# Loading the first attention operand groups during the projection stage, with the operand semaphores shared by both stages

A Trainium2 kernel in raw Bass, reviewed for correctness before it was run.

## The reference

~~~python
import numpy as np
import jax
import jax.numpy as jnp
def _softmax(x, axis=-1):
    return jax.nn.softmax(x, axis=axis)
def _gelu(x):
    return jax.nn.gelu(x, approximate=True)
def _silu(x):
    return jax.nn.silu(x)
def _sigmoid(x):
    return jax.nn.sigmoid(x)
def _layernorm(x, axis=-1, eps=1e-05):
    m = jnp.mean(x, axis=axis, keepdims=True)
    v = jnp.var(x, axis=axis, keepdims=True)
    return (x - m) / jnp.sqrt(v + eps)
def _scatter_add(tgt, idx, src, axis=0):
    return tgt.at[idx].add(src)
def _segment_sum(src, seg, n):
    return jax.ops.segment_sum(src, seg, n)
kernel_name = 'mk_seq_preln_d1_jaxref_r8_926a77'
def setup_inputs(seed: int=0):
    np.random.seed(seed)
    _w = jnp.asarray
    def _L0_attn_setup():
        import jax, jax.numpy as jnp
        import numpy as np
        HIDDEN = 256
        HEADS = 32
        HEAD_DIM = HIDDEN // HEADS
        MAX_POS = 64
        TABLE = 2 * MAX_POS - 1
        def _rel_bias(rel_pos, seq_len):
            pos = jnp.arange(seq_len)
            rel = pos[None, :] - pos[:, None] + (MAX_POS - 1)
            rel = jnp.clip(rel, 0, TABLE - 1)
            return rel_pos[rel].mean(axis=-1)
        key = jax.random.key(seed)
        k = jax.random.split(key, 6)
        B, S = (16, 64)
        return {'hidden_states': jax.random.normal(k[0], (B, S, HIDDEN), dtype=jnp.float32), 'wq': jax.random.normal(k[1], (HIDDEN, HIDDEN), dtype=jnp.float32) * 0.02, 'wk': jax.random.normal(k[2], (HIDDEN, HIDDEN), dtype=jnp.float32) * 0.02, 'wv': jax.random.normal(k[3], (HIDDEN, HIDDEN), dtype=jnp.float32) * 0.02, 'wo': jax.random.normal(k[4], (HIDDEN, HIDDEN), dtype=jnp.float32) * 0.02, 'rel_pos': jax.random.normal(k[5], (TABLE, HEAD_DIM), dtype=jnp.float32)}
    _L0_attn_in = _L0_attn_setup()
    def _L0_ffn_setup():
        import jax, jax.numpy as jnp
        import numpy as np
        GROUP_SIZE = 64
        def ternary_quant(w_fp32, g=GROUP_SIZE):
            w = w_fp32.astype(jnp.bfloat16)
            w_g = w.reshape(-1, g)
            scale = jnp.clip(jnp.mean(jnp.abs(w_g), axis=-1, keepdims=True), 1e-08, None)
            q = jnp.clip(jnp.round(w_g / scale), -1, 1)
            w_hat = (q * scale).reshape(w.shape)
            return w + jax.lax.stop_gradient(w_hat - w)
        def rms_norm(x):
            eps = jnp.finfo(x.dtype).eps.astype(jnp.float32)
            xf = x.astype(jnp.float32)
            inv = jax.lax.rsqrt(jnp.mean(xf * xf, axis=-1, keepdims=True) + eps)
            return (xf * inv).astype(x.dtype)
        key = jax.random.key(seed)
        k1, k2, k3 = jax.random.split(key, 3)
        B, S, D = (2, 256, 256)
        H = 4 * D
        x = jax.random.normal(k1, (B, S, D), dtype=jnp.float32).astype(jnp.bfloat16)
        w_gate_up = jax.random.normal(k2, (2 * H, D), dtype=jnp.float32) * 0.02
        w_proj = jax.random.normal(k3, (D, H), dtype=jnp.float32) * 0.02
        return {'x': x, 'w_gate_up': w_gate_up, 'w_proj': w_proj}
    _L0_ffn_in = _L0_ffn_setup()
    _d = {'L0_attn_hidden_states': _L0_attn_in['hidden_states'], 'L0_attn_wq': _L0_attn_in['wq'], 'L0_attn_wk': _L0_attn_in['wk'], 'L0_attn_wv': _L0_attn_in['wv'], 'L0_attn_wo': _L0_attn_in['wo'], 'L0_attn_rel_pos': _L0_attn_in['rel_pos'], 'L0_ffn_w_gate_up': _L0_ffn_in['w_gate_up'], 'L0_ffn_w_proj': _L0_ffn_in['w_proj']}
    _x0 = _d['L0_attn_hidden_states']
    _d['L0_attn_hidden_states'] = jax.random.normal(jax.random.fold_in(jax.random.key(seed), 1), (8, 512, 256), dtype=_x0.dtype)
    del _x0
    return _d
def reference(L0_attn_hidden_states, L0_attn_wq, L0_attn_wk, L0_attn_wv, L0_attn_wo, L0_attn_rel_pos, L0_ffn_w_gate_up, L0_ffn_w_proj):
    def _L0_attn_ref(hidden_states, wq, wk, wv, wo, rel_pos):
        import jax, jax.numpy as jnp
        import numpy as np
        HIDDEN = 256
        HEADS = 32
        HEAD_DIM = HIDDEN // HEADS
        MAX_POS = 64
        TABLE = 2 * MAX_POS - 1
        def _rel_bias(rel_pos, seq_len):
            pos = jnp.arange(seq_len)
            rel = pos[None, :] - pos[:, None] + (MAX_POS - 1)
            rel = jnp.clip(rel, 0, TABLE - 1)
            return rel_pos[rel].mean(axis=-1)
        B, S, _ = hidden_states.shape
        scale = jnp.sqrt(jnp.float32(HEAD_DIM))
        q = (hidden_states @ wq.T).reshape(B, S, HEADS, HEAD_DIM).transpose(0, 2, 1, 3)
        k = (hidden_states @ wk.T).reshape(B, S, HEADS, HEAD_DIM).transpose(0, 2, 1, 3)
        v = (hidden_states @ wv.T).reshape(B, S, HEADS, HEAD_DIM).transpose(0, 2, 1, 3)
        scores = jnp.einsum('bhqd,bhkd->bhqk', q, k) / scale
        scores = scores + _rel_bias(rel_pos, S)[None, None]
        attn = jax.nn.softmax(scores, axis=-1)
        ctx = jnp.einsum('bhqk,bhkd->bhqd', attn, v)
        ctx = ctx.transpose(0, 2, 1, 3).reshape(B, S, HIDDEN)
        return ctx @ wo.T
    def _L0_ffn_ref(x, w_gate_up, w_proj):
        import jax, jax.numpy as jnp
        import numpy as np
        GROUP_SIZE = 64
        def ternary_quant(w_fp32, g=GROUP_SIZE):
            w = w_fp32.astype(jnp.bfloat16)
            w_g = w.reshape(-1, g)
            scale = jnp.clip(jnp.mean(jnp.abs(w_g), axis=-1, keepdims=True), 1e-08, None)
            q = jnp.clip(jnp.round(w_g / scale), -1, 1)
            w_hat = (q * scale).reshape(w.shape)
            return w + jax.lax.stop_gradient(w_hat - w)
        def rms_norm(x):
            eps = jnp.finfo(x.dtype).eps.astype(jnp.float32)
            xf = x.astype(jnp.float32)
            inv = jax.lax.rsqrt(jnp.mean(xf * xf, axis=-1, keepdims=True) + eps)
            return (xf * inv).astype(x.dtype)
        wq_gu = ternary_quant(w_gate_up)
        gu = jnp.einsum('bsd,hd->bsh', x, wq_gu)
        gate, up = jnp.split(gu, 2, axis=-1)
        h = jax.nn.silu(gate) * up
        hn = rms_norm(h)
        wq_p = ternary_quant(w_proj)
        return jnp.einsum('bsh,dh->bsd', hn, wq_p)
    x = L0_attn_hidden_states
    x = x + _L0_attn_ref(_layernorm(x, axis=-1), L0_attn_wq, L0_attn_wk, L0_attn_wv, L0_attn_wo, L0_attn_rel_pos)
    x = x + _L0_ffn_ref(_layernorm(x, axis=-1), L0_ffn_w_gate_up, L0_ffn_w_proj)
    return x
_drawn_inputs = setup_inputs
def setup_inputs(seed=0):
    import zlib
    import numpy as np
    out = dict(_drawn_inputs(seed))
    spreads = {}
    factors = {'L0_attn_wq': 8.0,
     'L0_attn_wk': 8.0,
     'L0_attn_wv': 8.0,
     'L0_attn_wo': 8.0,
     'L0_attn_rel_pos': 8.0}
    for name, (base, spread) in spreads.items():
        noise = np.random.default_rng([zlib.crc32(name.encode()), seed]).standard_normal(out[name].shape)
        drawn = base * np.exp(spread * noise) if base else spread * noise
        out[name] = jnp.asarray(drawn.astype(out[name].dtype))
    for name, factor in factors.items():
        out[name] = (out[name] * factor).astype(out[name].dtype)
    return out
~~~

## The kernel before

This version passed the check below.

Parts that the change does not touch are left out, as marked.

~~~python
import concourse.bass as bass
from concourse import mybir
from contextlib import ExitStack
F32 = mybir.dt.float32
BF16 = mybir.dt.bfloat16
F16 = mybir.dt.float16
ALU = mybir.AluOpType
ACT = mybir.ActivationFunctionType
AX = mybir.AxisListType
P = 128
B, S, D = 8, 512, 256
H, HD = 32, 8
T = S // P
C = D // P
GH = 4
GB = H // GH
NG = B * GB
NBUF = 4
MAX_POS = 64
TABLE = 2 * MAX_POS - 1
KB = S // 32
NEAR = 160
EXT = 1024
PARTS = 3
QK_ROWS = 6 * HD
FAR_ROWS = PARTS * KB
S_ROWS = QK_ROWS + FAR_ROWS
ALL_ROWS = S_ROWS + PARTS
VW = 2 * HD
FF = 4 * D
FT = 2 * FF // P
QG = 64
LN_EPS = 1e-5
RMS_EPS = 1.1920928955078125e-07
UP = 256.0
NT = B * T
R0 = S - MAX_POS
N_GU = FT // 4
# ... lines 39 to 46 left out
def least(q, step, u, n):
    return q * step + u >= n if isinstance(q, int) else True
def below(q, step, u, n, count):
    return q * step + u + n < count if isinstance(q, int) else True
def make_link(eng, s_own):
    count = [0]
# ... lines 53 to 58 left out
        eng.wait_ge(s_own, marks[what])
    def link(ins):
        mark(ins, "")
        landed("")
    def reset():
        eng.sem_clear(s_own)
        count[0] = 0
    return link, reset, mark, landed
def build(nc, x, wq_t, wk_t, wv_t, wo_t, rel, rel_rev, w_gu, w_p, eye, anti, hot_c, far_hi, far_lo, key_rows, out):
    with ExitStack() as ctx:
        def sb(name, shape, dt=F32):
            return ctx.enter_context(nc.sbuf_tensor(name, shape, dt))
        def scratch(name, shape, dt):
            return nc.dram_tensor(name, shape, dt).ap()
        d = {}
        d["q_parts"] = scratch("q_parts", [NG, PARTS, HD * GH, S], BF16)
        d["k_parts"] = scratch("k_parts", [NG, PARTS, HD * GH, S], BF16)
        d["ctx_scr"] = scratch("ctx_scr", [B * H, HD, S], F32)
        d["inv_scr"] = scratch("inv_scr", [B * H, S], F32)
        for name in ("wq", "wk", "wv", "wo"):
            d[name] = sb(name, [P, C, D])
        d["id32"] = sb("id32", [P, P])
        d["id_bf"] = sb("id_bf", [P, P], BF16)
        d["id_16"] = sb("id_16", [P, P], F16)
        d["hot"] = sb("hot", [PARTS * 32, 32], BF16)
        d["near_t"] = sb("near_t", [PARTS * 32, NEAR], BF16)
        d["bias_q"] = sb("bias_q", [P, T, S])
        d["w_hat_gu"] = sb("w_hat_gu", [P, FT, D], BF16)
        d["w_hat_p"] = sb("w_hat_p", [P, C, FF], BF16)
        d["w_guT"] = sb("w_guT", [P, C, 2 * FF], BF16)
        d["w_pT"] = sb("w_pT", [P, FF // P, D], BF16)
        d["ps"] = ctx.enter_context(nc.psum_tensor("ps", [P, 8, S], F32))
        with ExitStack() as inner:
            d["v_all"] = inner.enter_context(nc.sbuf_tensor("v_all", [P, NG, T, GH * HD], F32))
            d["q_op"] = inner.enter_context(nc.sbuf_tensor("q_op", [P, NBUF, GH, S], BF16))
            d["k_op"] = inner.enter_context(nc.sbuf_tensor("k_op", [P, NBUF, GH, S], BF16))
            build_projections(nc, d, x, wq_t, wk_t, wv_t, wo_t, rel, rel_rev, w_gu, w_p, eye, anti, hot_c,
                              far_hi, far_lo, key_rows)
            next_stage = feed_forward(nc, d, x, out, inner)
            sync, gpsimd, vector, scalar, tensor = attention(nc, d, inner, next_stage)
            with nc.Block() as block:
                @block.sync
                def _(sp):
                    sync(sp)
                @block.gpsimd
                def _(pool):
                    gpsimd(pool)
                @block.vector
                def _(dve):
                    vector(dve)
                @block.scalar
                def _(act):
                    scalar(act)
                @block.tensor
                def _(pe):
                    tensor(pe)
    return nc
def build_projections(nc, d, x, wq_t, wk_t, wv_t, wo_t, rel, rel_rev, w_gu, w_p, eye, anti, hot_c,
                      far_hi, far_lo, key_rows):
    ps, v_all = d["ps"], d["v_all"]
    WB = 3 * D
    NQ = WB // QG
    with ExitStack() as ctx:
        def sb(name, shape, dt=F32):
            return ctx.enter_context(nc.sbuf_tensor(name, shape, dt))
        def sem(name):
            return ctx.enter_context(nc.semaphore(name))
        x_sb = sb("x_sb", [P, 2, T, D])
        xn = sb("xn", [P, T, D])
        xnT = sb("xnT", [P, 2, C, S])
        rest = sb("rest", [P, 2, S])
        split = sb("split", [P, 4, PARTS, S], BF16)
        stats = sb("stats", [P, T, 6])
        mean_var = sb("mean_var", [P, T, 2])
        var_eps = sb("var_eps", [P, T])
        rstd = sb("rstd", [P, T])
        consts = sb("consts", [P, 2, T])
        ext_scr = nc.dram_tensor("ext_scr", [1, EXT], F32).ap()
        ext_parts_scr = nc.dram_tensor("ext_parts_scr", [PARTS, EXT], BF16).ap()
        ends_scr = nc.dram_tensor("ends_scr", [2, PARTS], F32).ap()
        anti32 = sb("anti32", [P, P])
        rel_sb = sb("rel_sb", [1, 2, TABLE * HD])
        beta = sb("beta", [1, 2, TABLE])
        beta_rest = sb("beta_rest", [1, TABLE])
        beta_parts = sb("beta_parts", [1, PARTS, TABLE], BF16)
        ext = sb("ext", [1, EXT])
        ext_parts = sb("ext_parts", [1, PARTS, EXT], BF16)
        ends = sb("ends", [1, 2, PARTS])
        toep = sb("toep", [P, EXT - P])
        toepf = sb("toepf", [P, EXT - P])
        far_h = sb("far_h", [FAR_ROWS, S])
        far_l = sb("far_l", [FAR_ROWS, S])
        keys32 = sb("keys32", [FAR_ROWS + PARTS, S])
        far_rows = sb("far_rows", [FAR_ROWS, S], BF16)
# ... lines 153 to 179 left out
        parts_ready = sem("parts_ready")
        parts_out = [sem(f"parts_out{a}") for a in range(4)]
        v_done = sem("v_done")
        v_copied = sem("v_copied")
# ... lines 184 to 197 left out
        HALF = (EXT - P) // 4
# ... lines 199 to 207 left out
        with nc.Block() as block:
            @block.sync
            def _(sp):
                def load(q, u):
                    b = 2 * q + u
                    if least(q, 2, u, 2):
                        sp.wait_ge(xn_ready, b - 1)
                    sp.dma_start(x_sb[:, u, :, :], x[b].rearrange("(t p) d -> p t d", p=P)).then_inc(x_done[u], 16)
                def load_raw(q, u):
# ... lines 217 to 222 left out
                    sp.dma_start(w_raw[:, u, 2 * D:WB], w_p[P * u:P * u + P, bass.ds(D * q, D)]
                                 ).then_inc(raw_in[u], 16)
                load(0, 0)
                sp.dma_start(d["id32"][:], eye).then_inc(id_in, 16)
                for dst, src in ((rel_sb[:, 0, :], rel), (rel_sb[:, 1, :], rel_rev)):
                    sp.dma_start(dst, src).then_inc(rel_in, 16)
                for name, src in (("wq", wq_t), ("wk", wk_t), ("wv", wv_t), ("wo", wo_t)):
                    sp.dma_start(d[name][:], src.rearrange("(c p) n -> p c n", p=P)).then_inc(wts_in, 16)
                load(0, 1)
                load_raw(0, 0)
                for dst, src in ((anti32, anti), (hot32, hot_c), (far_h, far_hi), (far_l, far_lo),
                                 (keys32, key_rows)):
                    sp.dma_start(dst[:], src).then_inc(rel_in, 16)
                load_raw(0, 1)
                def shifted_rows():
                    sp.wait_ge(ext_ready, 1)
                    sp.dma_start(ext_scr, ext[:]).then_inc(ext_out, 16)
                    sp.dma_start(ext_parts_scr.unsqueeze(0), ext_parts[:]).then_inc(ext_out, 16)
                    sp.dma_start(ends_scr.unsqueeze(0), ends[:]).then_inc(ext_out, 16)
                    sp.wait_ge(ext_out, 48)
                    sp.dma_start(toep[:], bass.AP(ext_scr.tensor, 0, [[1, P], [1, EXT - P]])).then_inc(toep_in, 16)
                    for a in range(PARTS):
                        sp.dma_start(d["near_t"][32 * a:32 * a + 32, :],
                                     bass.AP(ext_parts_scr.tensor, a * EXT + R0 - 32, [[1, 32], [1, NEAR]])
                                     ).then_inc(toep_in, 16)
                        for e in range(2):
                            sp.dma_start(end_cols[KB * a:KB * a + KB, e:e + 1],
                                         ends_scr[e:e + 1, a:a + 1].broadcast_to([KB, 1])).then_inc(toep_in, 16)
                def static_rows():
                    sp.wait_ge(far_ready, 1)
                    n = NBUF * GH
                    for op, lo, rows in ((d["q_op"], QK_ROWS, far_rows), (d["k_op"], QK_ROWS, keys)):
                        hi = lo + rows.shape[0]
                        sp.dma_start(op[lo:hi].rearrange("r u h s -> r (u h) s"),
                                     rows[:].unsqueeze(1).broadcast_to([hi - lo, n, S])).then_inc(rows_in, 16)
                def body(q, u):
                    b = 2 * q + u
                    if below(q, 2, u, 2, B):
                        load(q + 1, u)
                    for a in range(4):
                        scr = (d["q_parts"], d["k_parts"])[a // 2]
                        g = GB * b + 4 * (a % 2)
                        sp.wait_ge(parts_ready, 4 * b + a + 1)
                        for i in range(PARTS):
                            sp.dma_start(scr[bass.ds(g, 4), i].rearrange("g r s -> g (r s)"),
                                         split[:, a, i, :]).then_inc(parts_out[a], 16)
                    if below(q, 2, u, 2, B):
                        load_raw(q + 1, u)
                    if isinstance(q, int) and b == 0:
                        shifted_rows()
                    if isinstance(q, int) and b == 1:
                        static_rows()
                span(sp, B, 2, body)
                for a in range(4):
                    sp.wait_ge(parts_out[a], 16 * PARTS * B)
                sp.wait_ge(rows_in, 32)
                sp.wait_ge(wts_in, 64)
            @block.gpsimd
            def _(pool):
                link, reset, _, _ = make_link(pool, pool_own)
                nc.gpsimd.memset(consts[:, 0, :], -0.5)
                link(nc.gpsimd.memset(consts[:, 1, :], LN_EPS))
                nc.gpsimd.memset(d["bias_q"][:], 0.0).then_inc(bias_zero, 1)
                def roots(q, u):
                    pool.wait_ge(var_ready, 2 * q + u + 1)
                    link(nc.gpsimd.tensor_tensor(var_eps[:], mean_var[:, :, 1], consts[:, 1, :], ALU.add))
                    nc.gpsimd.tensor_tensor(rstd[:], var_eps[:], consts[:, 0, :], ALU.pow).then_inc(rstd_ready, 1)
                def ternary(q, u):
                    b = 2 * q + u
                    pool.wait_ge(sign_ready, b + 1)
                    if least(q, 2, u, 1):
                        pool.wait_ge(hat_ready, b)
                    link(nc.gpsimd.tensor_tensor(w_hat[:].rearrange("p (g e) -> p g e", e=QG),
                                                 w_keep[:].rearrange("p (g e) -> p g e", e=QG),
                                                 w_scale[:].unsqueeze(2).broadcast_to([P, NQ, QG]), ALU.mult))
                    link(nc.gpsimd.tensor_tensor(w_dif[:], w_hat[:], w_bf[:, u], ALU.subtract))
                    nc.gpsimd.tensor_tensor(d["w_hat_gu"][:, bass.ds(2 * b, 2), :],
# ... lines 300 to 304 left out
                def body(q, u):
                    reset()
                    if below(q, 2, u, 1, B):
                        roots(q + u, 1 - u)
                    ternary(q, u)
                span(pool, B, 2, body)
            @block.vector
            def _(dve):
# ... lines 313 to 333 left out
                def bias_means():
                    dve.wait_ge(rel_in, 16 * 7)
                    link(nc.vector.tensor_reduce(beta[:], rel_sb[:].rearrange("o v (r e) -> o v r e", e=HD),
                                                 AX.X, ALU.add))
                    link(nc.vector.tensor_scalar(beta[:], beta[:], 1.0 / HD, None, ALU.mult))
                    link(nc.vector.tensor_copy(beta_parts[:, 0, :], beta[:, 1, :]))
                    link(nc.vector.tensor_tensor(beta_rest[:], beta[:, 1, :], beta_parts[:, 0, :], ALU.subtract))
# ... lines 341 to 354 left out
                def col(a):
                    return a.unsqueeze(2).broadcast_to([P, NQ, QG])
                def split_qk(q, u, a, step):
                    v, gain = a % 2, (HD ** -0.5, 1.0)[a // 2]
                    if step == 0:
                        dve.wait_ge(head_part, 4 * (2 * q + u) + a + 1)
                        mark(nc.vector.scalar_tensor_tensor(out=rest[:, v, :], in0=ps[:, 2 + a, :], scalar=gain,
                                                            in1=split[:, a, 0, :], op0=ALU.mult,
                                                            op1=ALU.subtract), "rest")
                    elif step == 1:
                        landed("rest")
                        mark(nc.vector.tensor_copy(split[:, a, 1, :], rest[:, v, :]), "second part")
# ... lines 367 to 370 left out
                def signs(q, u, step):
                    b = 2 * q + u
                    if step == 0:
# ... lines 374 to 376 left out
                        mark(nc.vector.tensor_reduce(w_sum[:], g3(w_abs[:]), AX.X, ALU.add), "sum")
                    elif step == 1:
                        if least(q, 2, u, 1):
                            dve.wait_ge(hat_ready, b)
                        landed("sum")
                        mark(nc.vector.tensor_scalar(w_scale[:], w_sum[:], 1.0 / QG, 1e-8, ALU.mult, ALU.max), "scale")
                    elif step == 2:
                        landed("scale")
                        mark(nc.vector.tensor_scalar(w_edge[:], w_scale[:], 0.5 + 2.0 ** -9, None, ALU.mult), "edge")
                    elif step == 3:
                        landed("edge")
                        mark(nc.vector.tensor_tensor(g3(w_big[:]), g3(w_abs[:]), col(w_edge[:]), ALU.is_gt), "big")
# ... lines 389 to 395 left out
                def body(q, u):
                    if not (isinstance(q, int) and q == 0 and u == 0):
                        reset()
                    more = below(q, 2, u, 1, B)
                    if more:
                        moments(q + u, 1 - u)
# ... lines 402 to 423 left out
                    split_qk(q, u, 3, 2)
                    if isinstance(q, int) and 2 * q + u == 1:
                        far_bias()
                span(dve, B, 2, body)
# ... lines 428 to 430 left out
            def _(act):
# ... lines 432 to 446 left out
                def bias_rows():
                    act.wait_ge(beta_ready, 1)
                    nc.scalar.copy(ext[:, 0:R0], beta[:, 0, 0:1].broadcast_to([1, R0]))
                    nc.scalar.copy(ext[:, R0:R0 + TABLE], beta[:, 0, :])
                    nc.scalar.copy(ext[:, R0 + TABLE:EXT],
                                   beta[:, 0, TABLE - 1:TABLE].broadcast_to([1, EXT - R0 - TABLE]))
                    nc.scalar.copy(ext_parts[:, :, 0:R0], beta_parts[:, :, 0:1].broadcast_to([1, PARTS, R0]))
                    nc.scalar.copy(ext_parts[:, :, R0:R0 + TABLE], beta_parts[:])
                    nc.scalar.copy(ext_parts[:, :, R0 + TABLE:EXT],
                                   beta_parts[:, :, TABLE - 1:TABLE].broadcast_to([1, PARTS, EXT - R0 - TABLE]))
                    nc.scalar.copy(ends[:, 0, :], beta_parts[:, :, 0])
                    nc.scalar.copy(ends[:, 1, :], beta_parts[:, :, TABLE - 1]).then_inc(ext_ready, 1)
                def near_bias():
# ... lines 460 to 465 left out
                    for qb in range(KB):
                        lo, hi = max(0, qb - 2) * 32, min(KB, qb + 3) * 32
                        qt, row = qb // 4, 32 * (qb % 4)
                        base = S - P - P * qt
                        nc.scalar.copy(d["bias_q"][row:row + 32, qt, lo:hi], toepf[row:row + 32, base + lo:base + hi])
                copy_T(0, 0)
                raw(0, 0)
                def body(q, u):
                    b = 2 * q + u
                    for a in range(4):
                        act.wait_ge(qk_done, 4 * b + a + 1)
                        if least(q, 2, u, 1):
                            act.wait_ge(parts_out[a], 16 * PARTS * b)
                        nc.scalar.activation(split[:, a, 0, :], ps[:, 2 + a, :], ACT.Copy,
                                             scale=(HD ** -0.5, 1.0)[a // 2]).then_inc(head_part, 1)
                    if isinstance(q, int) and b == 0:
                        bias_rows()
                    if below(q, 2, u, 1, B):
                        copy_T(q + u, 1 - u)
                    for t in range(T):
                        act.wait_ge(v_done, 4 * b + t + 1)
                        nc.scalar.copy(v_all[:, bass.ds(GB * b, GB), t, :],
                                       ps[:, 6 + t % 2, 0:D].rearrange("p (g c) -> p g c", g=GB)).then_inc(v_copied, 1)
                    if isinstance(q, int) and b == 1:
                        near_bias()
                    if below(q, 2, u, 1, B):
                        raw(q + u, 1 - u)
                span(act, B, 2, body)
            @block.tensor
            def _(pe):
# ... lines 496 to 498 left out
                def body(q, u):
                    b = 2 * q + u
                    pe.wait_ge(xT_copied, 2 * b + 2)
                    for a in range(4):
# ... lines 503 to 508 left out
                        last.then_inc(qk_done, 1)
                    if below(q, 2, u, 1, B):
                        transposes(pe, q + u, 1 - u)
                    for t in range(T):
# ... lines 513 to 532 left out
def feed_forward(nc, d, x, out, ctx):
    ps, w_guT, w_pT = d["ps"], d["w_guT"], d["w_pT"]
    NF = FF // P
    def sb(name, shape, dt=F32):
        return ctx.enter_context(nc.sbuf_tensor(name, shape, dt))
    def sem(name):
        return ctx.enter_context(nc.semaphore(name))
# ... lines 540 to 590 left out
    def sync(sp):
        def load(q, u):
            if least(q, 4, u, 4):
                sp.wait_ge(y_ready, 4 * q + u - 3)
# ... lines 595 to 604 left out
        def first_load(u):
            load(0, u)
        def others(all_stored):
            def body(q, u):
                if below(q, 4, u, 4, NT):
                    if not isinstance(q, int):
                        all_stored()
                    load(q + 1, u)
                if least(q, 4, u, 2):
                    store(*ahead(q, u, -2))
# ... lines 615 to 620 left out
    def gpsimd(pool):
        link, reset, _, _ = make_link(pool, pool_own)
        def constant(i):
            return consts[:, i:i + 1]
        for i, value in enumerate((-0.5, LN_EPS, RMS_EPS, UP)):
            last = nc.gpsimd.memset(constant(i), value)
        link(last)
# ... lines 628 to 640 left out
        def body(q, u):
            reset()
            if below(q, 4, u, 2, NT):
                layer_root(*ahead(q, u, 2))
            rms_root(q, u)
        span(pool, NT, 4, body)
    def vector(dve):
# ... lines 648 to 697 left out
        def others(last_inverses):
            def body(q, u):
                reset()
                hidden(q, u)
                if isinstance(q, int) and 4 * q + u == 0:
                    last_inverses()
                if below(q, 4, u, 2, NT):
                    moments(*ahead(q, u, 2))
                if below(q, 4, u, 3, NT):
                    context(*ahead(q, u, 3))
                if below(q, 4, u, 2, NT):
                    norm(*ahead(q, u, 2))
                if least(q, 4, u, 1):
# ... lines 711 to 715 left out
    def scalar(act):
# ... lines 717 to 722 left out
        def copy_h(q, u):
            t = 4 * q + u
            for a in range(2):
                act.wait_ge(ht_done, 2 * t + a + 1)
                if a == 0 and least(q, 4, u, 1):
                    act.wait_ge(down_done, t)
                nc.scalar.copy(h_T[:, a], h_ps[a]).then_inc(ht_copied, 1)
        def first_copy():
            copy_x(0, 0)
        def others():
            def body(q, u):
# ... lines 734 to 737 left out
                nc.scalar.activation(sil[:], ps[:, 2:4, :].rearrange("p b s -> p (b s)"), ACT.Silu,
                                     scale=1.0 / UP).then_inc(silu_done, 1)
                if below(q, 4, u, 1, NT):
                    copy_x(*ahead(q, u, 1))
                if least(q, 4, u, 1):
# ... lines 743 to 754 left out
    def tensor(pe):
# ... lines 756 to 788 left out
        def transpose_h(q, u):
            t = 4 * q + u
            for a, (part, ready) in enumerate(((h_hi, hi_ready), (h_lo, lo_ready))):
                pe.wait_ge(ready, t + 1)
                if least(q, 4, u, 1):
# ... lines 794 to 797 left out
        def down(q, u):
            t = 4 * q + u
            if least(q, 4, u, 1):
                pe.wait_ge(o_ready, t)
            if below(q, 4, u, 2, NT):
                pe.wait_ge(xt_copied, t + 3)
            for a in range(2):
                pe.wait_ge(ht_copied, 2 * t + a + 1)
                for j in range(NF):
                    last = nc.tensor.matmul(down_ps, h_T[:, a, j, :], w_pT[:, j, :],
                                            start=(a == 0 and j == 0), stop=(a == 1 and j == NF - 1))
            last.then_inc(down_done, 1)
        def first_products(step):
            if step < 2:
                project(0, step)
            else:
                transpose_x(0, 0)
        def others(banks_free):
            def body(q, u):
                gate_up(q, u)
                if below(q, 4, u, 1, NT):
                    transpose_x(*ahead(q, u, 1))
                if isinstance(q, int) and 4 * q + u == 1:
                    banks_free()
                if least(q, 4, u, 1):
                    transpose_h(*ahead(q, u, -1))
                if below(q, 4, u, 2, NT):
                    project(*ahead(q, u, 2))
                if least(q, 4, u, 1):
                    down(*ahead(q, u, -1))
            span(pe, NT, 4, body)
            transpose_h(NT // 4 - 1, 3)
            down(NT // 4 - 1, 3)
        return first_products, others
    return sync, gpsimd, vector, scalar, tensor
def attention(nc, d, ctx, next_stage):
    ps, v_all, bias_q, hot, near_t = d["ps"], d["v_all"], d["bias_q"], d["hot"], d["near_t"]
    def sb(name, shape, dt=F32):
        return ctx.enter_context(nc.sbuf_tensor(name, shape, dt))
    def sem(name):
        return ctx.enter_context(nc.semaphore(name))
    q_op, k_op = d["q_op"], d["k_op"]
    v_st = sb("v_st", [P, 2, T, GH, VW])
    probs = sb("probs", [P, 2, GH, S])
    row_max = sb("row_max", [P, 2, GH * T])
    max_rest = sb("max_rest", [P, GH * T])
    max_parts = sb("max_parts", [P, 2, PARTS * GH * T], BF16)
    max_rows = sb("max_rows", [PARTS * GH * T, 2, P], BF16)
    ctx_sb = sb("ctx_sb", [P, 2, S])
    ops_in = [sem(f"ops_in{u}") for u in range(NBUF)]
    s_done = [sem("s_done0"), sem("s_done1")]
    s_maxed = sem("s_maxed")
    own = sem("attn_own")
    maxp_ready = sem("maxp_ready")
    maxT_done = sem("maxT_done")
    maxr_ready = sem("maxr_ready")
    max_in = [sem("max_in0"), sem("max_in1")]
    st_done = sem("st_done")
    exp_done = sem("exp_done")
    ones_ready = sem("ones_ready")
    v_ready = sem("v_ready")
    pv_done = sem("pv_done")
    ctx_ready = sem("ctx_ready")
    ctx_out = [sem("ctx_out0"), sem("ctx_out1")]
    qk_used = sem("qk_used")
    hat_T = sem("hat_T")
    hat_copied = sem("hat_copied")
    sums_in = [sem("sums_in0"), sem("sums_in1")]
    inv_ready = sem("row_inv_ready")
    inv_out = [sem("inv_out0"), sem("inv_out1")]
    sums_sb = sb("sums_sb", [P, 2, GH * S // P])
    inv_sb = sb("inv_sb", [P, 2, GH * S // P])
    ff_sync, ff_gpsimd, ff_vector, ff_scalar, ff_tensor = next_stage
    def sync(sp):
        first_load, feed_forward_others = ff_sync(sp)
        def load(q, u):
            g = NBUF * q + u
            if least(q, NBUF, u, NBUF):
                sp.wait_ge(qk_used, g - NBUF + 1)
            row = 0
            for i, n in enumerate((3, 2, 1)):
                sp.dma_start(q_op[row:row + HD * n, u].rearrange("r h s -> r (h s)"),
                             d["q_parts"][g, 0:n].rearrange("a (r h) s -> (a r) (h s)", h=GH)
                             ).then_inc(ops_in[u], 16)
                sp.dma_start(k_op[row:row + HD * n, u].rearrange("r h s -> r (h s)"),
                             d["k_parts"][g, i].rearrange("(r h) s -> r (h s)", h=GH).unsqueeze(0)
                             .broadcast_to([n, HD, GH * S])).then_inc(ops_in[u], 16)
                row += HD * n
        def max_in_rows(q, u):
            g = NBUF * q + u
            sp.wait_ge(maxr_ready, g + 1)
            n = GH * T
            for a in range(PARTS):
                sp.dma_start(q_op[S_ROWS + a:S_ROWS + a + 1, u].rearrange("a h (t s) -> a (h t) s", s=P),
                             max_rows[n * a:n * a + n, u % 2, :]).then_inc(max_in[u % 2], 16)
        def store(q, u):
            g = NBUF * q + u
            sp.wait_ge(ctx_ready, g + 1)
            def context_out(h):
                sp.dma_start(d["ctx_scr"][GH * g + h], ctx_sb[32 * h:32 * h + HD, u % 2, :]
                             ).then_inc(ctx_out[u % 2], 16)
            context_out(0)
            if least(q, NBUF, u, 2):
                sp.wait_ge(inv_ready, g - 1)
            for h in range(GH):
                sp.dma_start(sums_sb[32 * h:32 * h + 32, u % 2, :],
                             ctx_sb[32 * h + HD:32 * h + HD + 1, u % 2, :]).then_inc(sums_in[u % 2], 16)
            for h in range(1, GH):
                context_out(h)
        def store_inv(q, u):
            g = NBUF * q + u
            sp.wait_ge(inv_ready, g + 1)
            sp.dma_start(d["inv_scr"][bass.ds(GH * g, GH)].rearrange("h (p s) -> (h p) s", s=GH * S // P),
                         inv_sb[:, u % 2, :]).then_inc(inv_out[u % 2], 16)
        for u in range(3):
            load(0, u)
        max_in_rows(0, 0)
        def body(q, u):
            if below(q, NBUF, u, 3, NG):
                load(*ahead(q, u, 3))
            if least(q, NBUF, u, 1):
                store(*ahead(q, u, -1))
            if below(q, NBUF, u, 1, NG):
                max_in_rows(*ahead(q, u, 1))
            if least(q, NBUF, u, 2):
                store_inv(*ahead(q, u, -2))
            if isinstance(q, int) and q > 0:
                for v in range(2):
                    sp.wait_ge(ctx_out[v], 16 * GH * GB // 2)
                    sp.wait_ge(inv_out[v], 16 * GB // 2)
                first_load(u)
        span(sp, NG, NBUF, body)
        store(NG // NBUF - 1, NBUF - 1)
        store_inv(NG // NBUF - 1, NBUF - 2)
        store_inv(NG // NBUF - 1, NBUF - 1)
        def all_stored():
            for v in range(2):
                sp.wait_ge(inv_out[v], 16 * NG // 2)
                sp.wait_ge(ctx_out[v], 16 * GH * NG // 2)
        feed_forward_others(all_stored)
    def gpsimd(pool):
        nc.gpsimd.memset(v_st[:], 1.0).then_inc(ones_ready, 1)
        pool.wait_ge(ones_ready, 1)
        def body(q, u):
            g = NBUF * q + u
            if least(q, NBUF, u, 2):
                pool.wait_ge(pv_done, T * (g - 1))
            nc.gpsimd.tensor_copy(v_st[:, u % 2, :, :, 0:HD].rearrange("p t h e -> p (t h) e"),
                                  v_all[:, g, :, :].rearrange("p t (h e) -> p (t h) e", h=GH)
                                  ).then_inc(v_ready, 1)
        span(pool, NG, NBUF, body)
        ff_gpsimd(pool)
    def vector(dve):
        link, reset, _, _ = make_link(dve, own)
        def split_max(q, u, step):
# ... lines 953 to 955 left out
            if step == 0:
# ... lines 957 to 962 left out
                nc.vector.tensor_scalar(part[0], row_max[:, u % 2, :], -1.0, None, ALU.mult).then_inc(own, 1)
            elif step == 1:
                dve.wait_ge(own, 1)
                nc.vector.scalar_tensor_tensor(out=max_rest[:], in0=row_max[:, u % 2, :], scalar=-1.0,
                                               in1=part[0], op0=ALU.mult, op1=ALU.subtract).then_inc(own, 1)
            elif step == 2:
                dve.wait_ge(own, 2)
                nc.vector.tensor_copy(part[1], max_rest[:]).then_inc(own, 1)
# ... lines 971 to 978 left out
        def maxima(q, u):
# ... lines 980 to 982 left out
            for i in range(GH * T):
# ... lines 984 to 988 left out
                last.then_inc(s_maxed, 1)
                if i in (1, 2, 3, 4) and least(q, NBUF, u, 1):
                    split_max(*ahead(q, u, -1), i - 1)
                if i == 8 and least(q, NBUF, u, 4):
                    invert(*ahead(q, u, -4))
        maxima(0, 0)
        maxima(0, 1)
        def body(q, u):
            if below(q, NBUF, u, 2, NG):
                maxima(*ahead(q, u, 2))
        span(dve, NG, NBUF, body)
# ... lines 1000 to 1007 left out
    def scalar(act):
# ... lines 1009 to 1034 left out
        def body(q, u):
            g = NBUF * q + u
            for kt in range(T):
                for pair in range(2):
                    act.wait_ge(st_done, 8 * g + 2 * kt + pair + 1)
                    if pair == 0 and (least(q, NBUF, u, 1) or kt >= 2):
                        act.wait_ge(pv_done, T * g + kt - 1)
                    bank = 2 + 2 * pair
                    nc.scalar.activation(probs[:, kt % 2, 2 * pair:2 * pair + 2, :],
                                         ps[:, bank:bank + 2, :], ACT.Exp).then_inc(exp_done, 1)
                if kt == 0 and least(q, NBUF, u, 1):
                    copy_ctx(*ahead(q, u, -1))
                if kt == 1 and below(q, NBUF, u, 1, NG):
                    copy_max(*ahead(q, u, 1))
        span(act, NG, NBUF, body)
# ... lines 1050 to 1053 left out
    def tensor(pe):
# ... lines 1055 to 1065 left out
        def scores(q, u, i):
            g = NBUF * q + u
            h, qt = i // T, i % T
            if i == 0:
                pe.wait_ge(ops_in[u], 96 * q + 96)
            if least(q, NBUF, u, 1) or i >= 2:
                pe.wait_ge(s_maxed, GH * T * g + i - 1)
            nc.tensor.matmul(ps[:, i % 2, :], q_op[0:S_ROWS, u, h, P * qt:P * qt + P],
                             k_op[0:S_ROWS, u, h, :], start=True, stop=True).then_inc(s_done[u % 2], 1)
        def max_T(q, u):
            g = NBUF * q + u
# ... lines 1077 to 1081 left out
        def shifted(q, u, kt, pair, between):
            g = NBUF * q + u
            if kt == 0 and pair == 0:
                pe.wait_ge(max_in[u % 2], 16 * PARTS * (2 * q + u // 2 + 1))
            if least(q, NBUF, u, 1) or kt >= 1:
                pe.wait_ge(exp_done, 8 * g + 2 * kt + pair - 1)
            for h in (2 * pair, 2 * pair + 1):
                last = nc.tensor.matmul(ps[:, 2 + h, :], k_op[0:ALL_ROWS, u, h, P * kt:P * kt + P],
                                        q_op[0:ALL_ROWS, u, h, :], start=True, stop=False,
                                        skip_group_check=True)
            if kt == T - 1 and pair == 1:
                last.then_inc(qk_used, 1)
            between()
            for h in (2 * pair, 2 * pair + 1):
# ... lines 1096 to 1126 left out
        def body(q, u):
            more = below(q, NBUF, u, 2, NG)
            for kt in range(T):
                def score(i):
# ... lines 1131 to 1135 left out
                if kt >= 1:
                    values(q, u, kt - 1)
                elif least(q, NBUF, u, 1):
                    values(*ahead(q, u, -1), T - 1)
                score(3)
                if kt == 1 and below(q, NBUF, u, 1, NG):
                    max_T(*ahead(q, u, 1))
                if kt >= 1 and isinstance(q, int) and NBUF * q + u == NG - 1:
                    if kt == 1:
                        pe.wait_ge(s_maxed, GH * T * NG)
# ... lines 1146 to 1154 left out
def kernel(**inputs):
# ... lines 1156 to 1160 left out
    def regroup(w):
        return np.ascontiguousarray(w.T.reshape(D, GB, GH, HD).transpose(0, 1, 3, 2).reshape(D, D))
    rel = a["L0_attn_rel_pos"]
    blk = np.arange(KB)
    row_kb = np.tile(blk, PARTS)
# ... lines 1166 to 1178 left out
    arrays["hot_c"] = np.tile(np.eye(32, dtype=f32)[::-1], (PARTS, 1))
# ... lines 1180 to 1184 left out
    aps = [nc.dram_tensor(f"in_{n}", v.shape, F32, kind="ExternalInput").ap() for n, v in arrays.items()]
    out = nc.dram_tensor("out_0", (B, S, D), F32, kind="ExternalOutput").ap()
# ... lines 1187 to 1190 left out
~~~

## The change

The attention stage used to open with the DMA loads of operand groups 0, 1 and 2, so the tensor engine waited for them right after the barrier between the two blocks. These groups depend only on batch 0 of the projections, whose parts reach DRAM long before that stage ends. The change issues the three loads from the sync engine during the last two projection batches, through a shared helper `load_operands`. The `ops_in` semaphores are allocated ahead of both stages so that their counts carry over.

~~~diff
--- before.py
+++ after.py
@@ -91,8 +91,9 @@
         with ExitStack() as inner:
             d["v_all"] = inner.enter_context(nc.sbuf_tensor("v_all", [P, NG, T, GH * HD], F32))
             d["q_op"] = inner.enter_context(nc.sbuf_tensor("q_op", [P, NBUF, GH, S], BF16))
             d["k_op"] = inner.enter_context(nc.sbuf_tensor("k_op", [P, NBUF, GH, S], BF16))
+            d["ops_in"] = [inner.enter_context(nc.semaphore(f"ops_in{u}")) for u in range(NBUF)]
             build_projections(nc, d, x, wq_t, wk_t, wv_t, wo_t, rel, rel_rev, w_gu, w_p, eye, anti, hot_c,
                               far_hi, far_lo, key_rows)
             next_stage = feed_forward(nc, d, x, out, inner)
             sync, gpsimd, vector, scalar, tensor = attention(nc, d, inner, next_stage)
@@ -112,8 +113,18 @@
                 @block.tensor
                 def _(pe):
                     tensor(pe)
     return nc
+def load_operands(sp, d, g, u):
+    row = 0
+    for i, n in enumerate((3, 2, 1)):
+        sp.dma_start(d["q_op"][row:row + HD * n, u].rearrange("r h s -> r (h s)"),
+                     d["q_parts"][g, 0:n].rearrange("a (r h) s -> (a r) (h s)", h=GH)
+                     ).then_inc(d["ops_in"][u], 16)
+        sp.dma_start(d["k_op"][row:row + HD * n, u].rearrange("r h s -> r (h s)"),
+                     d["k_parts"][g, i].rearrange("(r h) s -> r (h s)", h=GH).unsqueeze(0)
+                     .broadcast_to([n, HD, GH * S])).then_inc(d["ops_in"][u], 16)
+        row += HD * n
 def build_projections(nc, d, x, wq_t, wk_t, wv_t, wo_t, rel, rel_rev, w_gu, w_p, eye, anti, hot_c,
                       far_hi, far_lo, key_rows):
     ps, v_all = d["ps"], d["v_all"]
     WB = 3 * D
@@ -258,8 +269,13 @@
                 def body(q, u):
                     b = 2 * q + u
                     if below(q, 2, u, 2, B):
                         load(q + 1, u)
+                    if isinstance(q, int) and b >= B - 2:
+                        for a in range(4):
+                            sp.wait_ge(parts_out[a], 16 * PARTS)
+                        for g in ((0, 1), (2,))[b - (B - 2)]:
+                            load_operands(sp, d, g, g)
                     for a in range(4):
                         scr = (d["q_parts"], d["k_parts"])[a // 2]
                         g = GB * b + 4 * (a % 2)
                         sp.wait_ge(parts_ready, 4 * b + a + 1)
@@ -843,9 +859,9 @@
     max_rest = sb("max_rest", [P, GH * T])
     max_parts = sb("max_parts", [P, 2, PARTS * GH * T], BF16)
     max_rows = sb("max_rows", [PARTS * GH * T, 2, P], BF16)
     ctx_sb = sb("ctx_sb", [P, 2, S])
-    ops_in = [sem(f"ops_in{u}") for u in range(NBUF)]
+    ops_in = d["ops_in"]
     s_done = [sem("s_done0"), sem("s_done1")]
     s_maxed = sem("s_maxed")
     own = sem("attn_own")
     maxp_ready = sem("maxp_ready")
@@ -871,19 +887,10 @@
     def sync(sp):
         first_load, feed_forward_others = ff_sync(sp)
         def load(q, u):
             g = NBUF * q + u
-            if least(q, NBUF, u, NBUF):
-                sp.wait_ge(qk_used, g - NBUF + 1)
-            row = 0
-            for i, n in enumerate((3, 2, 1)):
-                sp.dma_start(q_op[row:row + HD * n, u].rearrange("r h s -> r (h s)"),
-                             d["q_parts"][g, 0:n].rearrange("a (r h) s -> (a r) (h s)", h=GH)
-                             ).then_inc(ops_in[u], 16)
-                sp.dma_start(k_op[row:row + HD * n, u].rearrange("r h s -> r (h s)"),
-                             d["k_parts"][g, i].rearrange("(r h) s -> r (h s)", h=GH).unsqueeze(0)
-                             .broadcast_to([n, HD, GH * S])).then_inc(ops_in[u], 16)
-                row += HD * n
+            sp.wait_ge(qk_used, g - NBUF + 1)
+            load_operands(sp, d, g, u)
         def max_in_rows(q, u):
             g = NBUF * q + u
             sp.wait_ge(maxr_ready, g + 1)
             n = GH * T
@@ -908,13 +915,13 @@
             g = NBUF * q + u
             sp.wait_ge(inv_ready, g + 1)
             sp.dma_start(d["inv_scr"][bass.ds(GH * g, GH)].rearrange("h (p s) -> (h p) s", s=GH * S // P),
                          inv_sb[:, u % 2, :]).then_inc(inv_out[u % 2], 16)
-        for u in range(3):
-            load(0, u)
         max_in_rows(0, 0)
         def body(q, u):
-            if below(q, NBUF, u, 3, NG):
+            if isinstance(q, int) and NBUF * q + u == 0:
+                load_operands(sp, d, NBUF - 1, NBUF - 1)
+            elif below(q, NBUF, u, 3, NG):
                 load(*ahead(q, u, 3))
             if least(q, NBUF, u, 1):
                 store(*ahead(q, u, -1))
             if below(q, NBUF, u, 1, NG):
~~~

## The check

The check is the build for the chip, then a run in the instruction-level simulator with its race detector on. The run must end, and the outputs must be finite and agree with the reference within bounds. The ways it can end:

A. it passes
B. a data race: two accesses to the same memory (SBUF, PSUM or DRAM) that nothing orders, a PSUM bank conflict among them
C. a semaphore race: a wait that different increments can meet, or an increment or clear that is not ordered with a wait and can change what the wait sees
D. deadlock or hang: instructions wait on each other for ever, whether the build finds the cycle, the simulator stops, or the run times out
E. NaN or inf turns up in an output or on the way
F. wrong values: finite, but they differ from the reference by more than the check allows
G. a read of memory that was never written or still holds another tile's data, or an access out of bounds
H. the build refuses the kernel: no space, an operand or instruction that the hardware rules do not allow, or a check of the builder such as low-precision accumulation
I. the chip stops the program with an error

## The review, before the run

**DRAM read after write (`q_parts`, `k_parts`).** Groups 0 to 2 all belong to batch 0, since `GB` is 8. They are written by the `a = 0` (q) and `a = 2` (k) DMAs at b = 0. Each `a` issues `PARTS` = 3 DMAs of 16 per batch, so batch 0 is worth 48 on `parts_out[a]`. The new code waits `sp.wait_ge(parts_out[a], 16 * PARTS)`, which is 48, for all four `a`.

Several DMAs share this semaphore, and the Trainium skill's page "DMA: Bandwidth & Descriptors" warns that a later DMA's early increments can fill an earlier one's count. That cannot happen here:
- Batch 1's DMAs need `parts_ready`.
- `parts_ready` follows the vector split, which follows `head_part`.
- ScalarE raises `head_part` for batch b only after `act.wait_ge(parts_out[a], 16 * PARTS * b)`.

Increment 49 therefore cannot exist until all of batch 0's 48 have landed. When sync enters b = 6, the counter has already been through 240. The wait is unambiguous and cannot block.

**Concurrent writes to the same scratch.** Batches 5, 6 and 7 write groups 40 to 63. The reads cover groups 0 to 2, so they are disjoint.

**`q_op` and `k_op` in SBUF.** Both are allocated in `inner` before `build_projections`, so the projection tiles cannot alias them. The only earlier writer in that stage is `static_rows`, which starts at row `QK_ROWS` = 48. The loads fill rows 0–23, 24–39 and 40–47. `rows_in` is not awaited before the loads, but the partitions are disjoint. No shown code reads the operands until attention.

**`ops_in` counts.** `load_operands` issues 2 × 3 DMAs of 16, which is 96. For q = 0 the tensor engine waits `96 * q + 96` = 96 per slot. Slots 0 to 2 get that from the first block and slot 3 from the second. Later loads add 96 per turn, ending at 1536 after 16 turns, as before.

**Loop forms.** `least` and `below` return True for a runtime q, so the last trip must be an integer trip. With B = 8 and step 2 that gives q = 3 and b = 6, 7. `b >= B - 2` selects exactly these: groups 0 and 1 at b = 6, group 2 at b = 7. Each is loaded once.

**Attention's sync stream.** At q = 0, u = 0 it loads group 3 into the never-used slot 3 without a wait, as before. The first call of `load` is now `ahead(0, 1, 3)` = (1, 0), so g = 4 and it waits `qk_used` ≥ 1. Dropping the `least` guard is safe because `load` never sees g < 4. The last call is g = 63, waiting for 60. At u = 1 of the last trip, 61 + 3 is not below 64.

**Slot reuse.** The second load of slot 0 follows `qk_used` ≥ 1. That is raised by a matmul that came after the tensor engine's wait on `ops_in[0]` ≥ 96. The old load, the read and the new load are therefore in order.

**Block boundary.** This is the least trusted place. The group 0–2 DMAs may still be in flight when the first block ends, and sync does not wait on `ops_in` there. The data is still ordered by the tensor engine's own wait in the second block. `ops_in` lives in `inner`, so closing `build_projections`' stack releases only its own semaphores. The remaining risk is a block exit that resets every semaphore, which would leave the tensor engine waiting for 96 for ever. Nothing shown does that. The visible clear is `reset`, which clears an engine's own link semaphore.

**Deadlock inside projections.** The added waits are on counts already reached. The loads wait for no consumer, so they only delay batch 6's and batch 7's part stores a little.

**Build, shapes and numerics.** The access patterns are the old ones moved into a function. Four semaphores move earlier, and the attention total is unchanged. No arithmetic changes.

Chances: A 0.87, B 0.04, C 0.03, D 0.03, E 0.00, F 0.01, G 0.01, H 0.01, I 0.00.

Forecast: A.

## The result

The version passed the check.

## Which parts matter

Each of these was run through the same check:

- the change without its part at lines 875 to 885 (from `if least(q, NBUF, u, NBUF):`) of the kernel before: passed the check

## Why

The change moves three groups of loads from the attention block into the projection block. It holds because each group's data is final, its slot is free, and its count reaches the tensor engine's wait.

**The scratch read.** Groups 0, 1 and 2 lie in batch 0, since `GB` is 8. Their writers are the batch 0 DMAs counted on `parts_out[a]`: `PARTS` = 3 DMAs of 16, so 48 per `a`. The new code waits `sp.wait_ge(parts_out[a], 16 * PARTS)` before loading.

Other batches share that semaphore, but they cannot supply the first 48. ScalarE runs `act.wait_ge(parts_out[a], 16 * PARTS * b)` before it raises `head_part` for batch b, so batch 1 waits for 48. The step from the vector split to `parts_ready` is in lines left out, so this link is inferred from what is visible.

By the time sync starts b = 6, it has waited for `parts_ready` ≥ 24 in batch 5. That already implies 240 on each `parts_out[a]`. The explicit wait is therefore met at once and may be redundant at this place; removing it was not run. One slip that would break it is to issue the same loads at b = 0 without a wait, next to the DMAs that write those groups (not run).

**The slots in SBUF.** `q_op` and `k_op` are entered on `inner` before `build_projections` opens its own stack, so no projection tile shares their bytes. The other DMA into them in that block is `static_rows`, which starts at `QK_ROWS` = 48. The helper writes rows 0–23, 24–39 and 40–47. Slots 0, 1 and 2 have no earlier reader.

**The counts.** Each call of `load_operands` makes six DMAs of 16, which is 96. The tensor engine waits `pe.wait_ge(ops_in[u], 96 * q + 96)`. At q = 0, slots 0 to 2 are filled in the first block and slot 3 in the second. For this the two blocks must use the same semaphores, which `ops_in = d["ops_in"]` ensures. Had attention kept its own list, no load would have raised it, since the helper raises `d["ops_in"]`, and the wait could never be met (not run).

**The trip that issues the loads.** The guard `isinstance(q, int) and b >= B - 2` needs q to be an integer on the last trip. The body of `span` is left out. The passing run shows that the loads are issued, because otherwise the tensor engine would wait for 96 for ever.

**The later loads.** `load` now always waits `qk_used` for `g - NBUF + 1`. Its first call has g = 4 and waits for 1, so slot 0 is not overwritten before its reader is done.

The run with the part at lines 875 to 885 left out keeps the old guard and the written-out DMAs, and it also passes. For every g that `load` still receives, `least(q, NBUF, u, NBUF)` is true, so the two forms do the same. That part is a rewrite, and the pass does not depend on it.

**The block boundary.** Sync leaves the first block without waiting on `ops_in`. The tensor engine's wait in the second block orders the data, and the pass shows that the full counts reach that wait in the simulator.

The evidence does not settle whether the change saves time, nor whether these DMAs are ever still in flight when the first block ends.

## On a chip

The pass leaves open how DMA completions interleave on the chip. The Trainium skill's page "DMA: Bandwidth & Descriptors" says that on a shared semaphore only a full count, with no later DMA able to add to it before it is complete, shows that the data landed; by the code, and by the link inferred above for the 48, the waits for 48 and 96 meet that. Nothing shown covers whether semaphore counts carry across the block boundary on a chip, or whether the earlier loads shorten the run.

## The review in hindsight

The forecast was right. The step that decided it was to count `ops_in` across both blocks: "Slots 0 to 2 get that from the first block and slot 3 from the second." The second deciding step was to show that "Increment 49 therefore cannot exist until all of batch 0's 48 have landed."

The review named the block boundary as the least trusted place and gave the right reason why the data stays ordered; the run closed the remaining doubt about a reset in the simulator. It also found that dropping the `least` guard changes nothing, which the run with that part left out bears out.

One small gap is real. "Four semaphores move earlier, and the attention total is unchanged" does not look at the projection stage, where four more semaphores are now live at once. The pass closes that.

## What to carry to other kernels

When a load is moved into an earlier stage, check at least three things: that its source is final there, that nothing else uses its destination in that stage, and that the semaphore its consumer waits on is the same object, with the same total, on both sides of the boundary. Where many DMAs share a semaphore, show that no later DMA can add to it before the awaited count is complete. When a guard is dropped, list the indices that still reach it; if it is true for every one of them, dropping it is only a rewrite.
